# A change to a kernel

A Trainium2 kernel in raw Bass. Each change is traced through the code before it is run; then its result is given, and at the end why.

## The inputs

The reference program's inputs, by name, type and shape:

~~~text
L0_attn_x: float32 [16, 512, 256]
L0_attn_w_qkv: float32 [256, 3072]
L0_attn_w_out: float32 [1024, 256]
L0_attn_q_scale: float32 [64]
L0_attn_k_scale: float32 [64]
L0_ffn_weight_int8: int8 [256, 256]
L0_ffn_weight_scale: float32 [256, 1]
L0_ffn_bias: float32 [256]
L1_attn_wq: float32 [256, 16, 64]
L1_attn_bq: float32 [16, 64]
L1_attn_wk: float32 [256, 16, 64]
L1_attn_bk: float32 [16, 64]
L1_attn_wv: float32 [256, 16, 64]
L1_attn_bv: float32 [16, 64]
L1_attn_wo: float32 [16, 64, 256]
L1_attn_bo: float32 [256]
L1_ffn_fast_b: float32 [16, 16]
L1_ffn_w_fc: float32 [1024, 256]
L1_ffn_w_proj: float32 [256, 1024]
L1_ffn_u: float32 [1024, 16]
L1_ffn_v: float32 [16, 256]
L1_ffn_gate: float32 []
~~~

## The kernel

This version passes the check below. Parts that the changes do not touch are left out, as marked.

~~~python
import itertools
import math
from contextlib import ExitStack
import numpy as np
import concourse.bass as bass
from concourse import mybir
from concourse.alu_op_type import AluOpType as ALU
F32 = mybir.dt.float32
F32R = mybir.dt.float32r
BF16 = mybir.dt.bfloat16
INT8, INT32 = (mybir.dt.int8, mybir.dt.int32)
ACT = mybir.ActivationFunctionType
AX = mybir.AxisListType
P = 128
B, S, DIM = (16, 512, 256)
# ... lines 16 to 20 left out
WS = 128
NW = S // WS
# ... lines 23 to 87 left out
def run_attention(nc, io, mem, psum):
    SC, TP, PJ, QK = (psum['sc'], psum['tp'], psum['pj'], psum['qk'])
    def spare(i):
        pair, w = divmod(i, NW)
        return w == 3 and pair % PAIRS not in (0, 6)
    def tp_bank(h, i):
        return TP if h == 0 else QK if spare(i) else SC[0][0]
    g = semaphores(nc, 'att', 'x_in', 'x_keep', 'xt_pe', 'xh_act', 'xl_dve', 'pj_pe', 'sq_act', 'rot_dve',
        'rot_pool', 'raw_dve', 'ss_dve', 'rl_act', 'rn_act', 'kn_pool', 'qt_pe', 'qt_dve', 'kt_pe', 'kt_act',
        'sc_pe', 'sm_dve', 'e_act', 'rc_dve', 'exn_pool', 't_pe', 'pt_act', 'pt_dve', 'pv_pe', 'ot_act', 'op_pe',
# ... lines 98 to 104 left out
    def span(w):
        lo, hi = (max(0, w - 1), min(NW - 1, w + 1))
# ... lines 107 to 121 left out
    class Half:
        def __init__(self, b, p, u, first, last):
            self.b, self.p, self.u, self.first, self.last = (b, p, u, first, last)
            self.pair = PAIRS * b + p
            self.window, self.w = (NW * self.pair + 2 * u, 2 * u)
            self.next_window, self.next_w = (self.window + 2, 2 - 2 * u)
# ... lines 128 to 180 left out
    def rotary(t, j):
        return mem['rot'][:, t, 2 * j:2 * j + 2, :].unsqueeze(2).to_broadcast([P, 2, 2, DH])
    w1_in = [nc.alloc_semaphore(f'att_w1_in{k}') for k in range(2)]
    W1_FIRST, W1_COUNT = (8, 2 * DC * 2)
    w1_hi, w1_lo = (mem[k][:, :, :, :].rearrange('p w c n -> p (w c n)') for k in ('w1_hi', 'w1_lo'))
    w1_raw = [flat(mem['xin'])[:, k * 512:(k + 1) * 512] for k in range(2)]
    def w1_columns(k):
        return slice(k * 512, (k + 1) * 512)
    def w1_piece(at):
        k = 2 * at.p + at.u - W1_FIRST
        return k if at.last and 0 <= k < W1_COUNT else None
    def x_bank(seq, k):
        return TP if (seq, k) == (0, 1) else QK
    def pe_x(e, seq, k):
        if seq:
            e.wait_ge(g['x_in'], 16 * seq)
        else:
            e.wait_ge(x_first[k], 16)
        if (seq, k) == (0, 0):
            e.wait_ge(g['ident_in'], 16)
        for c in range(DC):
            for t in range(2):
                col = (2 * c + t) * P
                last = e.transpose(x_bank(seq, k)[:, col:col + P], mem['xin'][:, 2 * k + t, c * P:(c + 1) * P],
                    ident[:, :])
        last.then_inc(g['xt_pe'], 1)
    def pe_project(e, seq, m, p, t, c):
        if p == 0 and t % 2 == 0 and c == 0:
            e.wait_ge(g['xl_dve'], 2 * seq + 1 + t // 2)
        if c == 0 and due(TT * m + t - 1):
            e.wait_ge(g['rot_dve'], TT * m + t - 1)
        if (seq, t, c) == (0, 0, 0):
            piece = [p in pairs for pairs in PIECES].index(True)
            e.wait_ge(g['wl_pool'], piece + 1)
            e.wait_ge(g['wl_dve'], piece + 1)
        for k, (a, w) in enumerate(((xhi, whi), (xhi, wlo), (xlo, whi))):
            last = e.matmul(PJ[t % 2][:, 0:3 * PW], a[:, c, t * P:(t + 1) * P],
                w[:, c, p * 3 * PW:(p + 1) * 3 * PW], start=c == 0 and k == 0, stop=c == DC - 1 and k == 2,
                skip_group_check=True)
        if c == DC - 1:
            last.then_inc(g['pj_pe'], 1)
    def pe_q_transpose(e, n, m, par):
        e.wait_ge(g['rot_pool'], TT * m + TT)
        if due(n):
            e.wait_ge(g['ot_act'], n)
        for t in range(TT):
            last = e.transpose(QK[:, t * P:(t + 1) * P], qr[par][:, t, 0:PW], ident[:, :])
        last.then_inc(g['qt_pe'], 1)
    def pe_k_transpose(e, m, par):
        e.wait_ge(g['qt_dve'], m + 1)
        e.wait_ge(g['kn_pool'], m + 1)
        for t in range(TT):
            last = e.transpose(QK[:, t * P:(t + 1) * P], qr[par][:, t, PW:2 * PW], ident[:, :])
        last.then_inc(g['kt_pe'], 1)
    def pe_scores(e, i, m, par, w):
        if w == 0:
            e.wait_ge(g['kt_act'], m + 1)
        for j in range(2):
            lo, hi, width = span(w + j)
            if due(2 * (i + j - 1)):
                e.wait_ge(g['sm_dve'], 2 * (i + j - 1))
            if j == 0 and due(i - 2):
                e.wait_ge(g['pt_dve'], i - 2)
            for h in range(2):
                e.matmul(SC[j][h][:, 0:width], qT[par][rows(h), (w + j) * WS:(w + j + 1) * WS],
                    kT[par][rows(h), lo * WS:(hi + 1) * WS], start=True, stop=True).then_inc(g['sc_pe'], 1)
    def pe_transpose_weights(e, i, w, h, follows):
        lo, hi, width = span(w)
        e.wait_ge(g['exn_pool'], 2 * i + h + 1)
        if due(i) and not (h and spare(i)):
            e.wait_ge(g['pt_dve' if h else 'pt_act'], i)
        if h and spare(i):
            seq, p = divmod(i // NW, PAIRS)
            if due(i // NW):
                e.wait_ge(g['ot_act'], i // NW)
            if p == 5 and seq + 1 < B:
                e.wait_ge(g['xl_dve'], 2 * (seq + 1) + 1)
        elif h and w % 2 == 0 and follows:
            e.wait_ge(g['sm_dve'], 2 * (i + 2) + 1)
        for k in range(hi - lo + 1):
# ... lines 261 to 270 stand in the diff
        last.then_inc(g['pv_pe'], 1)
    def pe_out_project(e, seq, k):
        if k:
            e.wait_ge(g['op_dve'], 2 * seq + 1)
        elif seq == 0:
            e.wait_ge(g['wo_in'], 16)
        for t in range(2):
            for c in range(HC):
                last = e.matmul(QK[:, t * DIM:(t + 1) * DIM], ot[:, c, (2 * k + t) * P:(2 * k + t + 1) * P],
                    wo[:, c, :], start=c == 0, stop=c == HC - 1)
        last.then_inc(g['op_pe'], 1)
    def pe_half(e, at):
        n, p, u, i, w = (at.pair, at.p, at.u, at.window, at.w)
        seq, pair = (at.b + (p + 2) // PAIRS, (p + 2) % PAIRS)
        if u == 0 and at.has_pair(-1):
            if p == 1 and not at.first:
                e.wait_ge(g['op_dve'], 2 * at.b)
            if p == 6 and not at.last:
                e.wait_ge(g['xl_dve'], 2 * (at.b + 1) + 1)
            pe_values(e, n - 1, (p - 1) % PAIRS)
        if at.has_next():
            pe_scores(e, at.next_window, n + u, at.next_par, at.next_w)
        if at.at(0, 1) and not at.first:
            pe_out_project(e, at.b - 1, 0)
        if not at.last:
            if at.at(5, 1):
                pe_x(e, at.b + 1, 0)
            if at.at(6, 1):
                pe_x(e, at.b + 1, 1)
        if u == 0:
            if at.has_pair(1):
                pe_q_transpose(e, n, n + 1, (p + 1) % 2)
            pe_transpose_weights(e, i, w, 0, at.has_next())
            if at.has_pair(2):
                pe_project(e, seq, n + 2, pair, w, 0)
                pe_project(e, seq, n + 2, pair, w, 1)
            pe_transpose_weights(e, i, w, 1, at.has_next())
            if at.has_pair(1):
                pe_k_transpose(e, n + 1, (p + 1) % 2)
            pe_transpose_weights(e, i + 1, w + 1, 0, at.has_next())
            pe_transpose_weights(e, i + 1, w + 1, 1, at.has_next())
            if at.has_pair(2):
                pe_project(e, seq, n + 2, pair, w + 1, 0)
                pe_project(e, seq, n + 2, pair, w + 1, 1)
        elif at.at(6, 1):
            pe_transpose_weights(e, i, w, 0, at.has_next())
            pe_transpose_weights(e, i, w, 1, at.has_next())
            pe_transpose_weights(e, i + 1, w + 1, 0, at.has_next())
            if at.has_pair(2):
                pe_project(e, seq, n + 2, pair, w, 0)
                pe_project(e, seq, n + 2, pair, w, 1)
            pe_transpose_weights(e, i + 1, w + 1, 1, at.has_next())
            if at.has_pair(2):
                pe_project(e, seq, n + 2, pair, w + 1, 0)
                pe_project(e, seq, n + 2, pair, w + 1, 1)
        else:
            pe_transpose_weights(e, i, w, 0, at.has_next())
            if at.has_pair(2):
                pe_project(e, seq, n + 2, pair, w, 0)
                pe_project(e, seq, n + 2, pair, w, 1)
            pe_transpose_weights(e, i, w, 1, at.has_next())
            if at.at(0, 1) and not at.first:
                pe_out_project(e, at.b - 1, 1)
            pe_transpose_weights(e, i + 1, w + 1, 0, at.has_next())
            if at.has_pair(2) and p == 0:
                pe_project(e, seq, n + 2, pair, w + 1, 0)
            pe_transpose_weights(e, i + 1, w + 1, 1, at.has_next())
            if at.has_pair(2) and p:
                pe_project(e, seq, n + 2, pair, w + 1, 0)
            if at.has_pair(2):
                pe_project(e, seq, n + 2, pair, w + 1, 1)
    def token_half(t, k):
        return t[:, :, 2 * k * P:(2 * k + 2) * P]
    def act_x(e, seq, k):
        e.wait_ge(g['xt_pe'], 2 * seq + k + 1)
        e.activation(token_half(xhi, k), x_bank(seq, k)[:, :].rearrange('p (c n) -> p c n', c=DC),
            ACT.Copy).then_inc(g['xh_act'], 1)
    def act_project(e, m, p, t):
        e.wait_ge(g['pj_pe'], TT * m + t + 1)
        e.activation(v[p % 4][:, t, :], PJ[t % 2][:, 2 * PW:3 * PW], ACT.Copy)
        e.activation(sq[:, t, :], PJ[t % 2][:, 0:2 * PW], ACT.Square).then_inc(g['sq_act'], 1)
    def act_norms(e, m, par):
# ... lines 353 to 355 left out
        e.activation(rn[:, par, :], rl[:, :], ACT.Exp, scale=-0.5).then_inc(g['rn_act'], 1)
    def act_k_evacuate(e, m, par):
        e.wait_ge(g['kt_pe'], m + 1)
        e.activation(kT[par][:, :], QK[:, :], ACT.Copy).then_inc(g['kt_act'], 1)
# ... lines 360 to 364 left out
    def act_evacuate_weights(e, i, w):
        lo, hi, width = span(w)
        e.wait_ge(g['t_pe'], 2 * i + 1)
        e.activation(pt_window(0, w), blocks(TP, w), ACT.Copy).then_inc(g['pt_act'], 1)
# ... lines 369 to 376 left out
    def act_half(e, at):
        n, p, u, i, w = (at.pair, at.p, at.u, at.window, at.w)
        ahead, next_i, next_w = (at.has_next(), at.next_window, at.next_w)
        if u == 0:
# ... lines 381 to 388 left out
            if ahead:
                act_exp(e, next_i, next_w, 0)
            act_evacuate_weights(e, i, w)
            if ahead:
                act_exp(e, next_i, next_w, 1)
                act_exp(e, next_i + 1, next_w + 1, 0)
# ... lines 395 to 399 left out
            if ahead:
                act_exp(e, next_i + 1, next_w + 1, 1)
        else:
# ... lines 403 to 410 left out
            if ahead:
                act_exp(e, next_i, next_w, 0)
                act_exp(e, next_i, next_w, 1)
                act_exp(e, next_i + 1, next_w + 1, 0)
            act_evacuate_weights(e, i + 1, w + 1)
            if ahead:
                act_exp(e, next_i + 1, next_w + 1, 1)
# ... lines 418 to 421 left out
        if w1_piece(at) is not None:
            act_next_weights(e, w1_piece(at))
    def dve_x(e, seq, k):
        e.wait_ge(g['xh_act'], 2 * seq + k + 1)
        e.tensor_tensor(token_half(xlo, k), x_bank(seq, k)[:, :].rearrange('p (c n) -> p c n', c=DC),
            token_half(xhi, k).bitcast(F32), ALU.subtract).then_inc(g['xl_dve'], 1)
    def dve_rotate(e, m, t):
        e.wait_ge(g['sq_act'], TT * m + t + 1)
        if due(TT * m + t - 1):
            e.wait_ge(g['rot_pool'], TT * m + t - 1)
        heads = 'p (k h d) -> p k h d'
        qk = PJ[t % 2][:, 0:2 * PW].rearrange(heads, k=2, h=2)
        e.tensor_tensor(ra[:, t % 2, :].rearrange(heads, k=2, h=2), qk, rotary(t, 0), ALU.mult)
        last = e.tensor_tensor(rb[:, t % 2, :].rearrange(heads, k=2, h=2), qk, rotary(t, 1), ALU.mult)
        last.then_inc(g['rot_dve'], 1)
    def dve_norms(e, m):
        e.wait_ge(g['sq_act'], TT * m + TT)
        e.tensor_reduce(ss[:, 0, :], sq[:, :, :].rearrange('p t (h d) -> p (t h) d', d=DH), AX.X,
            ALU.add).then_inc(g['raw_dve'], 1)
        e.wait_ge(g['raw_dve'], m + 1)
        e.tensor_scalar(ss[:, 1, :], ss[:, 0, :], NORM_FLOOR ** 2, None, ALU.max).then_inc(g['ss_dve'], 1)
    def dve_q_evacuate(e, m, par):
        e.wait_ge(g['qt_pe'], m + 1)
        e.tensor_copy(qT[par][:, :], QK[:, :]).then_inc(g['qt_dve'], 1)
    def dve_mask_max(e, i, par, w, h):
        lo, hi, width = span(w)
        off = (lo - w + 1) * WS
        e.wait_ge(g['sc_pe'], 2 * i + h + 1)
        if due(2 * i + h - 3):
            e.wait_ge(g['e_act'], 2 * i + h - 3)
        e.tensor_tensor_reduce(out=sm[h][w % 2][:, 0:width], in0=SC[w % 2][h][:, 0:width],
            in1=mem['mask'][:, off:off + width], scale=rn[:, par,
                4 * w + h:4 * w + h + 1], scalar=3e+38, op0=ALU.add,
            op1=ALU.min, accum_out=nm[:, w, h:h + 1]).then_inc(g['sm_dve'], 1)
    def dve_reciprocals(e, i, w):
        e.wait_ge(g['e_act'], 2 * i + 2)
        e.reciprocal(rc[:, w, :], rs[:, w, :]).then_inc(g['rc_dve'], 1)
    def dve_evacuate_weights(e, i, w):
        lo, hi, width = span(w)
        e.wait_ge(g['t_pe'], 2 * i + 2)
        e.tensor_copy(pt_window(1, w), blocks(tp_bank(1, i), w)).then_inc(g['pt_dve'], 1)
    def dve_residual(e, seq, k):
        e.wait_ge(g['op_pe'], 2 * seq + k + 1)
        if k == 0:
            e.wait_ge(g['x_keep'], 16 * (seq + 1))
            if due(seq):
                e.wait_ge(g['y_out'], 16 * seq)
        e.tensor_tensor(halves(mem['res'], k), QK[:, :], halves(mem['xres'], k), ALU.add).then_inc(g['op_dve'], 1)
    def dve_stats(e, seq, k):
        e.wait_ge(g['op_dve'], 2 * seq + k + 1)
        norm.stats(e, seq, mem['res'], (2 * k, 2 * k + 1))
    def dve_amax(e, seq, t):
        if t == 0:
            e.wait_ge(norm.sems['y_act'], seq + 1)
        col = TT * seq + t
        e.tensor_reduce(mem['amax'][:, col:col + 1], mem['res'][:, t, :], AX.X, ALU.max, apply_absolute_value=True)
    def dve_half(e, at):
        n, p, u, i, w = (at.pair, at.p, at.u, at.window, at.w)
        ahead, next_i, next_w, par = (at.has_next(), at.next_window, at.next_w, at.next_par)
        out = at.at(0, 1) and not at.first
        if u == 0 and at.has_pair(1):
            dve_rotate(e, n + 1, 3)
            dve_norms(e, n + 1)
        if u == 1 and at.has_pair(2):
            dve_rotate(e, n + 2, 1)
        if not at.first:
            if at.at(1, 0):
                dve_stats(e, at.b - 1, 1)
        if ahead:
            dve_mask_max(e, next_i, par, next_w, 0)
            dve_mask_max(e, next_i, par, next_w, 1)
        if not at.last:
            if at.at(5, 1):
                dve_x(e, at.b + 1, 0)
            if at.at(6, 1):
                dve_x(e, at.b + 1, 1)
        if u == 0 and at.has_pair(1):
            dve_q_evacuate(e, n + 1, (p + 1) % 2)
        if ahead:
            dve_mask_max(e, next_i + 1, par, next_w + 1, 0)
# ... lines 502 to 516 stand in the diff
            dve_weights_low(e, 3 + p // 2)
        if not at.first:
            for t, step in enumerate(((2, 1), (3, 0), (3, 1), (4, 0))):
                if at.at(*step):
                    dve_amax(e, at.b - 1, t)
    def pool_rotate(e, m, par, t):
        e.wait_ge(g['rot_dve'], TT * m + t + 1)
        half = 'p (h s d) -> p h s d'
        e.tensor_tensor(qr[par][:, t, :].rearrange(half, h=4, s=2), ra[:, t % 2, :].rearrange(half, h=4, s=2),
            rb[:, t % 2, :].rearrange(half, h=4, s=2)[:, :, ::-1, :], ALU.add).then_inc(g['rot_pool'], 1)
    def pool_k_norm(e, m, par):
        e.wait_ge(g['rn_act'], m + 1)
        e.wait_ge(g['rot_pool'], TT * m + TT)
        keys = qr[par][:, :, PW:2 * PW].rearrange('p t (h d) -> p t h d', d=DH)
        factor = rn[:, par, :].rearrange('p (t h) -> p t h', t=TT)[:, :, 2:4]
        e.tensor_tensor(keys, keys, factor.unsqueeze(3).to_broadcast([P, TT, 2, DH]),
            ALU.mult).then_inc(g['kn_pool'], 1)
    def pool_softmax(e, i, w):
        lo, hi, width = span(w)
        e.wait_ge(g['rc_dve'], i + 1)
        for h in range(2):
            row = ex[h][w][:, 0:width]
            e.tensor_scalar(row, row, 0.0, rc[:, w, h:h + 1], ALU.add, ALU.mult).then_inc(g['exn_pool'], 1)
    def pool_next_weights(e, k):
        e.wait_ge(g['w1_act'], k + 1)
        e.tensor_tensor(w1_lo[:, w1_columns(k)], w1_raw[k % 2], w1_hi[:, w1_columns(k)].bitcast(F32),
            ALU.subtract).then_inc(g['w1_pool'], 1)
    def pool_half(e, at):
        n, p, u, i, w = (at.pair, at.p, at.u, at.window, at.w)
        if u == 0 and at.has_pair(1):
            pool_rotate(e, n + 1, (p + 1) % 2, 3)
            pool_k_norm(e, n + 1, (p + 1) % 2)
        if u == 1 and at.has_pair(2):
            pool_rotate(e, n + 2, p % 2, 1)
        if at.has_next():
            pool_softmax(e, at.next_window, at.next_w)
            pool_softmax(e, at.next_window + 1, at.next_w + 1)
        if at.has_pair(2):
            pool_rotate(e, n + 2, p % 2, w)
        if at.at(1, 0) and not at.first:
            norm.rstd(e, at.b - 1)
        if at.first and (at.at(0, 1) or at.at(2, 1)):
            pool_weights_low(e, 3 + p // 2)
        if w1_piece(at) is not None:
            pool_next_weights(e, w1_piece(at))
    x_tiles = io['x'].rearrange('(b t p) d -> b p t d', t=TT, p=P)
    y_tiles = io['y1'].rearrange('(b t p) d -> b p t d', t=TT, p=P)
    with nc.Block() as block:
        @block.sync
        def _(e):
            def load(seq):
                e.wait_ge(g['xt_pe'], 2 * seq)
                e.dma_start(mem['xin'][:, :, :], x_tiles[seq]).then_inc(g['x_in'], 16)
            def keep(seq):
                e.wait_ge(g['op_dve'], 2 * seq)
                e.dma_start(mem['xres'][:, :, :], x_tiles[seq]).then_inc(g['x_keep'], 16)
            def store(seq):
                e.wait_ge(norm.sems['y_act'], seq + 1)
                e.dma_start(y_tiles[seq + 1], mem['res'][:, :, :]).then_inc(g['y_out'], 16)
            for k in range(2):
                e.dma_start(mem['xin'][:, 2 * k:2 * k + 2, :], x_tiles[0][:, 2 * k:2 * k + 2]).then_inc(x_first[k],
                    16)
            for k in range(len(PIECES)):
                dma_piece(e, k, 0)
                if k == 0:
                    e.dma_start(mem['trig'], io['trig'].rearrange('(t p) k d -> p t k d',
                        p=P)).then_inc(g['trig_in'], 16)
            for signal in w_in:
                e.wait_ge(signal, 16 * DC)
            e.dma_start(mem['wo'][:, :, :], io['wo0'].rearrange('(c p) n -> p c n', p=P)).then_inc(g['wo_in'], 16)
            e.dma_start(mem['xres'][:, :, :], x_tiles[0]).then_inc(g['x_keep'], 16)
            load(1)
            for b in range(B - 2):
                load(b + 2)
                keep(b + 1)
                store(b)
            keep(B - 1)
            store(B - 2)
            e.wait_ge(g['xt_pe'], 2 * B)
            raw = io['wqkv1'][:, DC:3 * DC, :].rearrange('p k n -> p (k n)')
# ... lines 597 to 649 left out
        def _(e):
# ... lines 651 to 665 left out
            for w in range(2):
                for h in range(2):
                    dve_mask_max(e, w, 0, w, h)
            for w in range(2):
                dve_reciprocals(e, w, w)
            run_halves(e, dve_half)
            for k in range(2):
                dve_residual(e, B - 1, k)
                dve_stats(e, B - 1, k)
# ... lines 675 to 695 left out
def attention_memory(nc, stack, shared):
    def sb(name, shape, dt=F32):
        return stack.enter_context(nc.sbuf_tensor('a_' + name, shape, dt))
    mem = {k: sb(k, v) for k, v in dict(scales=[P, 2, DH], rot=[P, TT, 4, DH], stage=[P, 3 * HD], wo=[P, HC, DIM],
        ot=[P, PAIRS, S], mask=[P, 3 * WS], half=[P, TT * 4], xin=[P, TT, DIM], xres=[P, TT, DIM], res=[P, TT,
            DIM], ra=[P, 2, 2 * PW], rb=[P, 2, 2 * PW],
        sq=[P, TT, 2 * PW], ss=[P, 2, TT * 4], rl=[P, TT * 4], rn=[P, 2, TT * 4], nm=[P, NW, 2], rs=[P, NW, 2],
        rc=[P, NW, 2], **Norm.buffers('ln1')).items()}
# ... lines 704 to 709 left out
    mem['weights'] = sb('pt', [P, 2 * NW * 3 * WS])
    pt = mem['weights'][:, :].rearrange('p (h k n) -> p h k n', h=2, k=NW)
# ... lines 712 to 722 left out
        'qk': ps('qk')}
def run_layers(nc, io, mem, psum):
# ... lines 725 to 1231 left out
        kv, at, square = (kv_unit(b, c), at_unit(b, c), square_unit(b, c))
# ... lines 1233 to 1330 left out
        e.tensor_scalar(mem['at'], mem['z'], factor, term, ALU.mult, ALU.add).then_inc(g['at_dve'], 1)
# ... lines 1332 to 1371 left out
    def dve_stats(e, norm, added, s, rows, k):
        e.wait_ge(g[added], 2 * s + k + 1)
        norm.stats(e, s, rows, (2 * k, 2 * k + 1))
# ... lines 1375 to 1380 left out
    def dve_last_step(e, c):
# ... lines 1382 to 1390 left out
        if c == 4:
            for k in range(2):
                dve_stats(e, n3, 'y3_pool', s, y3_rows(s), k)
    def dve_step(e, b, c):
        kv, at = (kv_unit(b, c), at_unit(b, c))
# ... lines 1396 to 1410 left out
        if c == 6 and inside(b - 1) and b < B:
            for k in range(2):
                dve_stats(e, n3, 'y3_pool', b - 1, y3_rows(b - 1), k)
# ... lines 1414 to 1427 left out
        if c in (1, 2) and inside(b - 3) and b < B:
            dve_stats(e, n4, 'y4_pool', b - 3, y3_rows(b - 3), c - 1)
        if c in (4, 5) and inside(b + 2):
            dve_stats(e, n2, 's2_pool', b + 2, y2_rows(b + 2), c - 4)
# ... lines 1432 to 1446 left out
        if c == 3 and b >= B:
            for k in range(2):
                dve_stats(e, n4, 'y4_pool', b - 3, y3_rows(b - 3), k)
# ... lines 1450 to 1504 left out
        square, at = (square_unit(b, c), at_unit(b, c))
# ... lines 1506 to 1702 left out
~~~

## The check

Each version is built for the chip and then run in the instruction-level simulator with its race detector on. The run must end, and the outputs must be finite and agree with the reference within bounds. A version can fail by a data race, a semaphore race, a deadlock, NaN or inf, wrong values, a read of memory that it has not written, or a refusal by the build. The simulator fills memory that was never written with NaN and refuses most reads of bytes that still belong to an earlier tile.

## Change 1, to the kernel above

~~~diff
--- before.py
+++ after.py
@@ -261,10 +261,11 @@
             last = e.transpose(tp_bank(h, i)[:, k * P:(k + 1) * P], ex[h][w][:, k * P:(k + 1) * P], ident[:, :])
         last.then_inc(g['t_pe'], 1)
     def pe_values(e, n, p):
-        e.wait_ge(g['pt_act'], NW * n + NW)
-        e.wait_ge(g['pt_dve'], NW * n + NW)
         for k in range(NW):
             lo, hi, width = span(k)
+            if k in (0, 2):
+                e.wait_ge(g['pt_act'], NW * n + NW - 1 + k // 2)
+                e.wait_ge(g['pt_dve'], NW * n + NW - 1 + k // 2)
             for h in range(2):
                 last = e.matmul(QK[rows(h), lo * WS:(hi + 1) * WS], v[p % 4][:, k, rows(h)], pt_keys(h, k),
                     start=k == 0, stop=k == NW - 1, skip_group_check=True)
@@ -502,15 +503,21 @@
         if out:
             dve_residual(e, at.b - 1, 0)
         dve_evacuate_weights(e, i, w)
-        if ahead:
+        if ahead and u == 1 and spare(i + 1):
+            dve_evacuate_weights(e, i + 1, w + 1)
             dve_mask_max(e, next_i + 1, par, next_w + 1, 1)
             dve_reciprocals(e, next_i, next_w)
-        if out:
-            dve_stats(e, at.b - 1, 0)
-            dve_residual(e, at.b - 1, 1)
-        dve_evacuate_weights(e, i + 1, w + 1)
-        if ahead:
             dve_reciprocals(e, next_i + 1, next_w + 1)
+        else:
+            if ahead:
+                dve_mask_max(e, next_i + 1, par, next_w + 1, 1)
+                dve_reciprocals(e, next_i, next_w)
+            if out:
+                dve_stats(e, at.b - 1, 0)
+                dve_residual(e, at.b - 1, 1)
+            dve_evacuate_weights(e, i + 1, w + 1)
+            if ahead:
+                dve_reciprocals(e, next_i + 1, next_w + 1)
         if at.has_pair(2):
             dve_rotate(e, n + 2, w)
         if at.first and (at.at(0, 1) or at.at(2, 1)):
~~~

### Trace

1. The diff, in order.
- Hunk 1, `pe_values`: the waits on `pt_act` and `pt_dve` at `NW * n + NW` ahead of the loop are removed. Inside the loop, `k == 0` waits for both at `NW*n + NW - 1`, and `k == 2` for both at `NW*n + NW`. The matmuls write PSUM bank `QK` and read `v` and `pt`.
- Hunk 2, `dve_half`: when `ahead and u == 1 and spare(i + 1)`, `dve_evacuate_weights(i + 1)` moves ahead of `dve_mask_max(next_i + 1, ..., 1)` and `dve_reciprocals(next_i)`. The else arm is the old text. It touches `pt_dve`, `sm_dve`, `rc_dve`, banks `QK`/`SC`, and `pt`.

2. Constants. `NW = S // WS` = 4. `spare(i)` holds when `w == 3 and pair % PAIRS not in (0, 6)`. `pt_act` and `pt_dve` go up by one per window, so the count 4n+3 means windows 0, 1, 2 of pair n have been copied, and 4n+4 means all four.

3. Hunk 1, the data in `pt`. `pe_values` for key block k outputs columns `lo*WS:(hi+1)*WS`: k=0 needs query windows 0 and 1; k=1 needs 0, 1, 2; k=2 needs 1, 2, 3; k=3 needs 2 and 3. Does k=1 read window 3? By its output columns 0:384, no. The exact form of `pt_keys` is not printed, but the width fits. The k=2 wait for 4n+4 comes ahead of the first use of window 3. The `pt` operand is covered by the split waits.

4. Hunk 1, the `pt` reuse. Could window 0 of pair n+1 overwrite `pt` while `pe_values(n)` reads it? Both evacuations wait for `t_pe` from transposes that PE issues after `pe_values`; MATMULs complete in program order, so that increment follows the reads. This is unaffected.

5. Hunk 1, the output bank. The removed wait guarded more than `pt`. `tp_bank(h, i)` returns `QK if spare(i)` for h=1. So for a pair such as n=2 (p=2), window i=11: `pe_transpose_weights(e, 11, 3, 1, ...)` transposes into `QK[:, 0:128]` and `QK[:, 128:256]` (lo=2, hi=3, so two blocks) and increments `t_pe` to 24. DVE then runs `dve_evacuate_weights(e, 11, 3)`: waits `t_pe >= 24`, reads `blocks(tp_bank(1, i), w)`, that is `QK`, and increments `pt_dve` to 12.

6. What does PE do next? In `pe_half` for n=2, u=1, after that transpose, `pe_project` for pair 4 with t=3. Its wait is `rot_dve >= TT*m + t - 1` = 4*4+2 = 18, meaning rotations through t=1 of m=4. DVE does that one at the top of the same half (`dve_rotate(e, n + 2, 1)`), ahead of the evacuation. It therefore says nothing about window 11; the t=2 rotation that follows the evacuation is not awaited there.

7. Then `pe_half` for n=3, u=0 opens with `pe_values(e, 2, 2)`. Its two extra waits belong to p==1 and p==6; at p=3 neither is reached. The new k=0 wait is `pt_act >= 11` and `pt_dve >= 11`. `pt_dve` = 11 is set by the copy of window 10. After that PE issues `e.matmul(QK[rows(h), 0:256], ..., start=True)`.

8. Is there any other line that orders the DVE read of `QK` for window 11 ahead of that matmul? `pt_act >= 11` comes from ACT's copy of window 10 out of `TP`, unrelated. `pe_scores` with its `sm_dve` and `kt_act` waits comes after `pe_values` in `pe_half`. Before the transpose of window 11, the waits (`exn_pool`, `ot_act >= 2`) are all earlier than the read. So between PE's k=0 write and DVE's read no semaphore stands. The old `pt_dve >= 12` was that order. The k=2 wait arrives after eight blocks' worth of writing: k=0 covers columns 0:256 and k=1 covers 0:384, the very columns the window 11 transpose occupies.

9. Does hunk 2 close it? It makes the order on DVE: evacuate 10, evacuate 11, then mask and reciprocals. That brings the read earlier, but PE still accepts `pt_dve` = 11, which holds before the read of window 11 finishes, and even before it starts. It shortens the window; it does not order it. The Trainium skill's page on PSUM says a TensorE write and a VectorE access in one bank and quadrant at the same time is a `PSUM_COLLISION`, with wrong data for the reader, and asks for semaphore guards by bank and quadrant. Rows h=0 and h=1 together cover the partitions DVE reads, so the quadrants coincide.

10. How many trips? Every spare pair: p = 1 to 5 and 7. For p=5, `pe_values` is issued at at.p=6, which additionally waits `xl_dve >= 2*(b+1)+1`; `dve_x(e, b+1, 0)` runs in half (5,1) ahead of the evacuations, so that does not help. For p=0, `at.p == 1`, window 3 sits in `SC[0][0]`, and pair 6 likewise: there `QK` is not read for weights, so the early start is harmless.

11. Hunk 2, deadlock question. Evacuating i+1 sooner makes DVE wait `t_pe >= 2(i+1)+2` before `dve_mask_max(next_i + 1, 1)`. Does PE need that mask or the reciprocals before the transpose? In the non-(6,1) arm, the h=1 transpose of w=2 waits `sm_dve >= 2(i+2)+1`, the first mask of the next window, already issued. Window 3 has odd w and takes the spare path: `ot_act >= n`, and for p=5 `xl_dve`, both from earlier. The intervening projection waits only for earlier rotations. ACT's `act_exp(next_i + 1, ..., 0)` needs the h=0 mask, also ahead; its h=1 exp follows the evacuation. Some ACT lines are left out, but no cycle shows in the printed ones.

12. Hunk 2, dropped `out` arm. `out` needs `at.at(0, 1)`, where pair % PAIRS is 0 and `spare` is false, so the old arm runs. Increments of `pt_dve`, `sm_dve` and `rc_dve` keep their own order. This holds.

13. Weighing. The reorder on DVE is sound. The relaxed k=0 wait leaves PE's write of `QK` unordered with DVE's read of the spare window's transposed weights, on every pair with p in 1–5 and 7. Wrong values could follow on a bad schedule, but the unordered access to one bank is met first by a race detector. The forecast is a data race on `QK`.

Verdict before the run: it fails with a data race (chance of passing: 5 in 100).

### Result

The version failed with a data race.

~~~text
PsumBankConflict: PSUM bank conflict (core 0): PE WRITE(qk) and the earlier DVE READ(qk) both use PSUM bank 7, partitions 0-31, and nothing orders them: the earlier instruction is DVE instruction #99 and engine PE is only synchronized with DVE instructions through #98.
Prior Instruction I-9235 : DVE TensorCopy wait:S[att_t_pe]>=16 out=[dt.float32@a_pt_set+2560:[[3072, 128], [256, 2], [1, 128]]] in=[dt.float32@qk_set:[[512, 128], [1, 256]]]  update:S[att_pt_dve]++1
Current Instruction I-17774 :  PE Matmult wait:S[att_pt_dve]>=7 out=[dt.float32@qk_set:[[512, 64], [1, 256]]] in=[dt.float32@a_pt_set+128:[[3072, 128], [1, 256]], dt.float32@a_v1_set:[[512, 128], [1, 64]]] start_tensor_calc=True stop_tensor_calc=False tile_size=(128, 64) tile_position=(0, 0) 
~~~

## Trying a fix

Steps 5 to 8 found this fault. DVE #99 waits `att_t_pe` >= 16, so it copies window 7 out of bank 7, `qk`; the Matmult waits `att_pt_dve` >= 7, which window 6 supplies. The `k == 0` wait must require 8 where window 3 is spare.

~~~diff
--- before.py
+++ after.py
@@ -266,5 +266,5 @@
             if k in (0, 2):
                 e.wait_ge(g['pt_act'], NW * n + NW - 1 + k // 2)
-                e.wait_ge(g['pt_dve'], NW * n + NW - 1 + k // 2)
+                e.wait_ge(g['pt_dve'], NW * n + NW - int(k == 0 and not spare(NW * n + NW - 1)))
             for h in range(2):
                 last = e.matmul(QK[rows(h), lo * WS:(hi + 1) * WS], v[p % 4][:, k, rows(h)], pt_keys(h, k),
~~~

For a spare window the first matmul now waits for all four DVE copies, so the read of `QK` is ordered before it; the ACT wait stays split, since ACT copies from `TP`. Pairs 0 and 6 keep the early start, with `op_dve` and `xl_dve` waits guarding other uses of `QK`. The DVE reorder needs only earlier masks and `t_pe` counts; the left-out ACT lines leave a small risk of a deadlock or hidden race. Chance of passing: 90 in 100.

The patched version passed the check.

The run confirms that the one changed wait clears the reported race, and that the left-out ACT lines hide no fault the check finds; it was not run on a chip. The patch cures the fault. It gives up the early start of `k == 0` on the DVE count for pairs whose window 3 is spare; pairs 0 and 6 keep it. No other printed place needs mending. The DVE reorder was not run alone.

## Why change 1 failed

The removed wait had a second job: the same `pt_dve` count that says the operand is ready also says that `QK` is free. The matmuls of `k` = 0 and 1 in `pe_values` need only the first three windows of `pt` between them, but the bank that the first one writes needs the fourth DVE copy wherever `tp_bank(1, i)` is `QK`. Before the change, waiting for `NW * n + NW` gave that order.

A chip could be harmed: the Trainium skill's PSUM page says a TensorE write and a VectorE read in one bank and quadrant at the same time raise `PSUM_COLLISION` and mostly spoil the read, and the matmul may also overwrite unread weights (not run).

The trace in hindsight. Steps 5 to 8 decided it, on pair 2; the run stopped earlier, on pair 1. Step 8 has one false count: "eight blocks' worth of writing" should be ten, since k=0 writes two blocks and k=1 three, for each of two heads. Step 3 rests on `pt_keys`, which is left out, and step 11 partly on left-out ACT lines. The patched version keeps the early three-window wait on `pt_act` and the reordered DVE arm. Its pass supports step 11, and supports step 3 directly on pairs 0 and 6, where both waits at k=0 still ask for three windows.

To carry over. When a wait is split or lowered because its operand data is ready earlier, check which other buffer the old count protected: here the same `pt_dve` count also freed the PSUM bank that the first matmul overwrites, on the windows where a helper picks that bank.
